# A change to a kernel

A Trainium2 kernel in raw Bass. Each change is traced through the code before it is run; then its result is given, and at the end why.

## The inputs

The reference program's inputs, by name, type and shape:

~~~text
x: float32 [32, 128, 128]
ctx_1024: float32 [32, 128, 128]
L0_attn_w_in: float32 [384, 128]
L0_attn_b_in: float32 [384]
L0_attn_w_out: float32 [128, 128]
L0_attn_b_out: float32 [128]
L0_xattn_wq: float32 [1024, 128]
L0_xattn_wk: float32 [1024, 128]
L0_xattn_wv: float32 [1024, 128]
L0_xattn_wo: float32 [128, 1024]
L0_ffn_up: float32 [8, 256, 128]
L0_ffn_gate: float32 [8, 256, 128]
L0_ffn_down: float32 [8, 128, 256]
L0_ffn_router: float32 [8, 128]
L0_ffn_w_up_s: float32 [256, 128]
L0_ffn_w_gate_s: float32 [256, 128]
L0_ffn_w_down_s: float32 [128, 256]
~~~

## The kernel

This version passes the check below. Parts that the changes do not touch are left out, as marked.

~~~python
from contextlib import ExitStack
import concourse.bass as bass
from concourse import mybir
F32 = mybir.dt.float32
BF16 = mybir.dt.bfloat16
U32 = mybir.dt.uint32
ALU = mybir.AluOpType
ACT = mybir.ActivationFunctionType
AX = mybir.AxisListType
NB = 32
NH = 16
NE = 8
S_SELF = float(8.0 ** -0.5)
S_X = 0.125
CHUNKS = [19, 13]
DEPTH = 4
SINP = [0, 0, 0, 0]
LEAD = {"A": 1.3, "B1": -2.5, "B2": -1, "C": -1.2, "D": 0, "E": 0.15, "F": 0, "tile": 2.4, "rate": 0.5}
TILES = [n + 7 for n in CHUNKS]
NT = sum(TILES)
def on(*args, **kw):
    return args, kw
def op_activation(e, *x, **k):
    return e.activation(*x, **k)
def op_bn_aggr(e, *x, **k):
    return e.bn_aggr(*x, **k)
def op_bn_stats(e, *x, **k):
    return e.bn_stats(*x, **k)
def op_matmul(e, *x, **k):
    return e.matmul(*x, **k)
def op_max(e, *x, **k):
    return e.max(*x, **k)
def op_max_index(e, *x, **k):
    return e.max_index(*x, **k)
def op_memset(e, *x, **k):
    return e.memset(*x, **k)
def op_reciprocal(e, *x, **k):
    return e.reciprocal(*x, **k)
def op_scalar_tensor_tensor(e, *x, **k):
    return e.scalar_tensor_tensor(*x, **k)
def op_tensor_copy(e, *x, **k):
    return e.tensor_copy(*x, **k)
def op_tensor_reduce(e, *x, **k):
    return e.tensor_reduce(*x, **k)
def op_tensor_scalar(e, *x, **k):
    return e.tensor_scalar(*x, **k)
def op_tensor_tensor(e, *x, **k):
    return e.tensor_tensor(*x, **k)
def op_transpose(e, *x, **k):
    return e.transpose(*x, **k)
def op_load_expert(e, at, index_g, index_d):
    at.append(e.value_load(index_g, min_val=0, max_val=7 * 512))
    at.append(e.value_load(index_d, min_val=0, max_val=7 * 256))
def op_matmul_expert(e, out, lhsT, table, at):
    return e.matmul(out, lhsT, table[:, bass.ds(at[0], 512)], start=True, stop=True)
def op_matmul_expert2(e, out, lhs, table, at):
    e.matmul(out, lhs[:, 0, :], table[:, bass.ds(at[1], 128)], start=True, stop=False)
    return e.matmul(out, lhs[:, 1, :], table[:, bass.ds(at[1] + 128, 128)], start=False, stop=True)
def op_dma_start(e, *x):
    return e.dma_start(*x)
def op_scatter(e, out, index, in_):
    return e.indirect_dma_start(out=out, out_offset=bass.IndirectOffsetOnAxis(ap=index, axis=0), in_=in_,
                                in_offset=None)
def op_gather(e, out, in_, index):
    return e.indirect_dma_start(out=out, out_offset=None, in_=in_,
                                in_offset=bass.IndirectOffsetOnAxis(ap=index, axis=0))
def size(ap):
    n = 1
    for k in ap.shape[1:]:
        n *= k
    return n
def pe_ns(fn, x, k):
# ... lines 73 to 80 left out
    if fn is op_transpose:
        return n * (0.84 if w.dtype == F32 else 0.42)
    ns = n / 2.4 * (4 if w.dtype == F32 else 1)
    return ns * {32: 0.35, 64: 0.63}.get(out.shape[0], 1)
def dve_ns(fn, x, k):
    n = max(size(a) for a in (*x[0:2], k.get("out"), k.get("in0")) if hasattr(a, "shape"))
    return (105 if fn is op_reciprocal else 65) + 1.05 * n
def act_ns(fn, x, k):
    return 53 + 0.83 * size(x[0]) + (93 if "accum_out" in k else 0) + (93 if "bias" in k else 0)
def pool_ns(fn, x, k):
    return 210 + (1.98 if size(x[0]) < 512 or x[-1] is ALU.add else 1.55) * size(x[0])
DMA_NS = 2400
def when(toks):
    t = 0
    for k in toks:
        if isinstance(k, Ring):
            s = k.next()
            t = max(t, when(s.free) if s else 1e9)
        elif isinstance(k, (list, set)) or (isinstance(k, tuple) and (not k or isinstance(k[0], tuple))):
            t = max(t, when(k))
        elif k:
            t = max(t, k[2])
    return t
class Queue:
    def __init__(self, sem, cost, lag):
        self.sem, self.n, self.ops, self.seen, self.cost, self.lag, self.clock = sem, 0, [], {}, cost, lag, 0
    def wait(self, *toks):
        for t in toks:
            if t is None:
                continue
            if isinstance(t, list):
                self.wait(*t)
                continue
            sem, val, _ = t
            if self.seen.get(id(sem), 0) < val:
                self.seen[id(sem)] = val
                self.ops.append(lambda e, sem=sem, val=val: e.wait_ge(sem, val))
    def do(self, fn, what, *toks, sig=True):
        self.wait(*toks)
        self.clock = max(self.clock, when(toks)) + self.cost(fn, *what)
        if not sig:
            self.ops.append(lambda e: fn(e, *what[0], **what[1]))
            return None
        self.n += 1
        self.ops.append(lambda e: fn(e, *what[0], **what[1]).then_inc(self.sem, 1))
        return (self.sem, self.n, self.clock + self.lag)
    def dma(self, stream, out, in_, *toks):
        return self.dma_by(op_dma_start, stream, on(out, in_), *toks)
    def dma_by(self, fn, stream, what, *toks):
        self.wait(*toks)
        stream[1] += 16
        self.clock = max(self.clock, when(toks)) + (450 if fn is op_dma_start else 1000)
        self.ops.append(lambda e: fn(e, *what[0]).then_inc(stream[0], 16))
        return (stream[0], stream[1], self.clock + DMA_NS)
class Slot:
    def __init__(self, ap, i):
        self.ap, self.i, self.free, self.held = ap, i, [], False
    def release(self, *toks):
        self.free = list(toks)
        self.held = False
class Ring:
    def __init__(self, aps):
        self.slots, self.at = [Slot(a, i) for i, a in enumerate(aps)], 0
    def next(self):
        n = len(self.slots)
        for i in range(n):
            s = self.slots[(self.at + i) % n]
            if not s.held:
                return s
        return None
    def take(self):
        s = self.next()
        assert s, f"all buffers are held: {self.slots[0].ap}"
        self.at = (s.i + 1) % len(self.slots)
        s.held = True
        return s, s.free
class Banks(Ring):
    def next(self):
        return min((s for s in self.slots if not s.held), key=lambda s: when(s.free), default=None)
def build(nc, A):
    ctx = ExitStack()
    with ctx:
        def sb(name, shape, dt=F32):
            return ctx.enter_context(nc.sbuf_tensor(name, shape, dt))
        def sem(name):
            return ctx.enter_context(nc.semaphore(name))
        def stream(name):
            return [sem(name), 0]
        pe, dve, act, pool, sp = (Queue(sem(f"q_{n}"), cost, lag) for n, cost, lag in (
            ("pe", pe_ns, 200), ("dve", dve_ns, 140), ("act", act_ns, 180), ("pool", pool_ns, 90), ("sp", None, 0)))
        P = ctx.enter_context(nc.psum_tensor("P", [128, 8, 512], F32))
        bank = [P[:, k, :] for k in range(8)]
        ps = Banks(bank)
        ident = sb("ident", [128, 128])
        identb = sb("identb", [128, 128], BF16)
        cos = sb("cos", [128, 128])
        sin = sb("sin", [128, 128])
        mask = sb("mask", [128, 128], BF16)
        iota = sb("iota", [128, 8])
# ... lines 180 to 184 left out
        OH = sb("OH", [128, NB, NE], BF16)
# ... lines 186 to 193 left out
        woutT = sb("woutT", [128, 128])
        wqT = sb("wqT", [128, 8, 128])
        wkT = sb("wkT", [128, 8, 128])
        wvT = sb("wvT", [128, 8, 128])
        woT = sb("woT", [128, 8, 128])
# ... lines 199 to 203 left out
        def staged(parts):
            s, free = stage.take()
            st = stage_stream[(stage.at - 1) % 4]
            for dst, src in parts:
                t = sp.dma(st, dst(s.ap), src, *free)
            return s, t
        stage_stream = [stream(f"d_st{i}") for i in range(4)]
        d_c = stream("d_c")
        for dst, src in ((ident, A["ident"]), (cos, A["cos"]), (sin, A["sin"]), (iota, A["iota"]),
                         (bqk, A["bqk"]), (bv, A["bvb"]),
                         (bo, A["bob"]), (steps, A["steps"]), (tri[:, :, :].rearrange("p a b -> p (a b)"), A["tri"])):
            t_c = sp.dma(d_c, dst[:, :], src)
        t_z = pool.do(op_memset, on(zero[:, :], 0.0))
        t_on = pool.do(op_memset, on(ones[:, :], 1.0))
        d_zero = stream("d_zero")
        t_idb = dve.do(op_tensor_copy, on(identb[:, :], ident[:, :]), t_c)
        t_nh = pool.do(op_memset, on(nhalf[:, :], -0.5))
        maskf, free = stage.take()
        st = stage_stream[(stage.at - 1) % 4]
        t = sp.dma(st, maskf.ap[:, 0, :], A["mask"])
        t_mask = dve.do(op_tensor_copy, on(mask[:, :], maskf.ap[:, 0, :]), t)
        maskf.release(t_mask)
        upf, free = stage.take()
        st = stage_stream[(stage.at - 1) % 4]
        t = sp.dma(st, upf.ap[:, 0, :], A["upper"])
        t_up = dve.do(op_tensor_copy, on(upper[:, :], upf.ap[:, 0, :]), t)
        upf.release(t_up)
        flip = [0]
        def evac(out, in_, *toks):
            flip[0] ^= 1
            if flip[0]:
                return dve.do(op_tensor_copy, on(out, in_), *toks)
            return act.do(op_activation, on(out, in_, ACT.Copy), *toks)
        def turn(s, t, n, outs, rows=128):
            done = []
            for b0 in range(0, n, 4):
                k = min(4, n - b0)
                p, pf = ps.take()
                for j in range(k):
                    tt = pe.do(op_transpose, on(p.ap[:, j * 128:j * 128 + rows],
                                                          s.ap[0:rows, b0 + j, :], ident[0:rows, 0:rows]),
                               t, t_c, *pf, sig=(j == k - 1))
                    pf = []
                ts = []
                for n_, (o, i) in enumerate(outs(b0, k, p.ap)):
                    if n_:
                        flip[0] ^= 1
                    ts.append(evac(o, i, tt))
                p.release(*ts)
                done += ts
                last = tt
            s.release(last)
            return done
        def v3(ap, k):
            return ap[:, 0:k * 128].rearrange("p (a n) -> p a n", a=k)
        W = {}
        def setup_a():
            s, t = staged([(lambda a: a[:, 0:3, :], A["L0_attn_w_in"].rearrange("(a p) d -> p a d", p=128)),
                           (lambda a: a[:, 3, :], A["L0_attn_w_out"])])
            W["a"] = turn(s, t, 4, lambda b0, k, p: [
                (winT[:, 0:256].rearrange("p (j d h) -> p j h d", j=2, d=8),
                 p[:, 0:256].rearrange("p (j h d) -> p j h d", j=2, d=8)),
                (winT[:, 256:384], p[:, 256:384]), (woutT[:, :], p[:, 384:512])])
            yield [ps]
            for name, dst in (("L0_xattn_wk", wkT), ("L0_xattn_wq", wqT)):
                src = A[name].rearrange("(t h f e) d -> h e f t d", t=8, h=2, e=2)
                s, t = staged([(lambda a, q=2 * h + e: a[32 * q:32 * q + 32, :, :], src[h, e])
                               for h in range(2) for e in range(2)])
                W[name] = turn(s, t, 8, lambda b0, k, p, dst=dst: [(dst[:, b0:b0 + 4, :], v3(p, 4))])
                yield [ps]
            s, t = staged([(lambda a: a[:, :, :], A["L0_xattn_wv"].rearrange("(t p) d -> p t d", p=128))])
            W["wv"] = turn(s, t, 8, lambda b0, k, p: [(wvT[:, b0:b0 + 4, :], v3(p, 4))])
            yield [ps]
            s, t = staged([(lambda a: a[:, :, :], A["L0_xattn_wo"].rearrange("o (t p) -> o t p", p=128))])
            W["wo"] = turn(s, t, 8, lambda b0, k, p: [(woT[:, b0:b0 + 4, :], v3(p, 4))])
            yield [ps]
        def setup_f():
# ... lines 281 to 283 left out
            W["f"] = []
            for half in range(2):
                for q, name in ((0, "L0_ffn_gate"), (1, "L0_ffn_up")):
                    src = A[name][4 * half:4 * half + 4].rearrange("e (t p) c -> p (e t) c", p=128)
                    s, t = staged([(lambda a: a[:, :, :], src)])
                    W["f"] += turn(s, t, 8, lambda b0, k, p, q=q, half=half: [
                        (wgu[:, 4 * half + b0 // 2:4 * half + b0 // 2 + 2, 256 * q:256 * q + 256],
                         p[:, :].rearrange("p (e n) -> p e n", e=2))])
                    yield [ps]
                src = A["L0_ffn_down"][4 * half:4 * half + 4].rearrange("e c (t h) -> c e t h", t=2)
                s, t = staged([(lambda a: a[:, :, :].rearrange("p (e t) h -> p e t h", t=2), src)])
                W["f"] += turn(s, t, 8, lambda b0, k, p, half=half: [
                    (wd[:, 4 * half + b0 // 2:4 * half + b0 // 2 + 2, :, :].rearrange("p e t n -> p (e t) n"), v3(p, 4))])
                yield [ps]
            s, t = staged([(lambda a: a[:, 0:2, :], A["L0_ffn_w_gate_s"].rearrange("(t p) c -> p t c", p=128)),
                           (lambda a: a[:, 2:4, :], A["L0_ffn_w_up_s"].rearrange("(t p) c -> p t c", p=128)),
                           (lambda a: a[:, 4:6, :], A["L0_ffn_w_down_s"].rearrange("c (t h) -> c t h", t=2))])
            def outs(b0, k, p):
                if b0 == 0:
                    return [(wgu[:, NE, :], p[:, :])]
                return [(wd[:, NE, :, :], v3(p, 2))]
            W["f"] += turn(s, t, 6, outs)
            yield ()
        xs = Ring([sb(f"x{i}", [128, 128]) for i in range(3)])
        d_x = [stream(f"d_x{i}") for i in range(3)]
        cs = Ring([sb(f"cx{i}", [128, 128]) for i in range(2)])
        d_cx = [stream(f"d_cx{i}") for i in range(2)]
        xab = Ring([sb(f"xab{i}", [128, 128]) for i in range(5)])
# ... lines 312 to 321 left out
        QS = Ring([sb(f"QS{i}", [75, NH, 128], BF16) for i in range(3)])
        KS = [sb(f"KS{i}", [75, NH, 128], BF16) for i in range(3)]
# ... lines 324 to 326 left out
        PS = Ring([sb(f"PS{i}", [128, 4, 128]) for i in range(4)])
# ... lines 328 to 335 left out
        t12 = Ring([sb(f"t12_{i}", [128, 4, 128]) for i in range(4)])
        rot = Ring([sb(f"rot{i}", [128, 2, 8, 128]) for i in range(2)])
        V = Ring([sb(f"V{i}", [128, NH, 64]) for i in range(2)])
        mxs = Ring([sb(f"mxs{i}", [128, 16]) for i in range(2)])
        mx = Ring([sb(f"mx{i}", [128, 16]) for i in range(8)])
        PX = Ring([sb(f"PX{i}", [128, 4, 128]) for i in range(3)])
        PT = Ring([sb(f"PT{i}", [128, 4, 128]) for i in range(3)])
# ... lines 343 to 375 left out
        def load(b, key, ring, st, name):
            s, free = ring.take()
            i = s.i
            loads[key, b] = (s, sp.dma(st[i], s.ap[:, :], A[name][b], *free))
        def norm(x_ap, out, *toks):
            s, free = st6.take()
            a = dve.do(op_bn_stats, on(s.ap[:, 0:6], x_ap), *toks, *free)
            a = dve.do(op_bn_aggr, on(s.ap[:, 6:8], s.ap[:, 0:6]), a)
            a = dve.do(op_tensor_scalar, on(s.ap[:, 8:9], s.ap[:, 7:8], 1e-5, None, ALU.add), a)
            a = pool.do(op_tensor_tensor, on(s.ap[:, 9:10], s.ap[:, 8:9], nhalf[:, :], ALU.pow), a, t_nh)
            yield a
            o, free = out
            a = dve.do(op_tensor_scalar, on(o, x_ap, s.ap[:, 6:7], s.ap[:, 9:10], ALU.subtract, ALU.mult),
                       a, *free)
            s.release(a)
            return a
        def transp(src, dst, toks, ring):
            p, pf = ring.take()
            a = pe.do(op_transpose, on(p.ap[:, 0:128], src, ident[:, :]), *toks, *pf)
            d, df = dst
            c = evac(d, p.ap[:, 0:128], a, *df)
            p.release(c)
            return a, c
        ST = {}
        passed = set()
        def stage_a(b):
# ... lines 402 to 447 left out
            K = KS[i]
            Z = A["z_qk"]
            ts = sp.dma(d_zs[b % 2], Z[b].rearrange("j m p t -> p j m t"), pt.ap[:, :, :, :], a)
            for g in range(3):
                for m in range(3):
                    sp.dma(d_sk[i], Q.ap[24 * g + 8 * m:24 * g + 8 * m + 8, :, :],
                           Z[b, 0, g].rearrange("(d h) t -> d h t", d=8), ts, *Qf)
                td = sp.dma(d_sk[i], K[24 * g:24 * g + 24, :, :],
                            Z[b, 1].rearrange("m (d h) t -> (m d) h t", d=8), ts, t_ks, *Qf)
            pt.release(ts)
            ST["A", b] = (xa, t2, vp, tv, Q, K, td)
        def stage_b1(b):
            xa, t2, vp, tv, Q, K, td = ST["A", b]
            yield [td, ps]
            m, mf = mxs.take()
            for g in range(4):
                p, pf = ps.take()
                for c in range(4):
                    h = 4 * g + c
                    t = pe.do(op_matmul, on(p.ap[:, c * 128:c * 128 + 128], Q.ap[0:72, h, :],
                                                           K[0:72, h, :], start=True, stop=True),
                              td, *pf, sig=(c == 3))
                    pf = []
                yield t
# ... lines 472 to 477 left out
            f = nmf[b % 2]
            a = dve.do(op_tensor_scalar, on(f[:, 0, :], m.ap[:, :], -1.0, None, ALU.mult), t, *nf)
            m.release(a)
            a = dve.do(op_tensor_copy, on(n.ap[:, 0, :], f[:, 0, :]), a)
            a = dve.do(op_tensor_tensor, on(f[:, 1, :], f[:, 0, :], n.ap[:, 0, :], ALU.subtract), a)
            a = dve.do(op_tensor_copy, on(n.ap[:, 1, :], f[:, 1, :]), a)
            a = dve.do(op_tensor_tensor, on(n.ap[:, 2, :], f[:, 1, :], n.ap[:, 1, :], ALU.subtract), a)
            yield [a, ps]
            p, pf = ps.take()
            pb = p.ap[0:48, 0:64].bitcast(BF16)
            a = pe.do(op_transpose, on(pb, n.ap[:, :, :].rearrange("p a h -> p (a h)"), identb[:, :]),
                      a, t_idb, *pf)
            c = act.do(op_activation, on(nmT[b % 2][:, :], pb, ACT.Copy), a, ST.get(("nmT", b % 2)))
            p.release(c)
            n.release(a)
            t = sp.dma(d_zn[b % 2], A["z_nm"][b], nmT[b % 2][:, :], c)
            tn = sp.dma(d_nm[b % 2], Q.ap[72:75, :, :], A["z_nm"][b].rearrange("(j h) t -> j h t", j=3), t)
            ST["nmT", b % 2] = t
            ST["B1", b] = tn
        def stage_b2(b):
            xa, t2, vp, tv, Q, K, td = ST["A", b]
            tn = ST["B1", b]
            yield [tn, ps]
            prev = []
            for g in range(4):
                p, pf = ps.take()
                for c in range(4):
                    h = 4 * g + c
                    t = pe.do(op_matmul, on(p.ap[:, c * 128:c * 128 + 128], K[0:75, h, :], Q.ap[0:75, h, :],
                                            start=True, stop=True), tn, *pf, sig=(c == 3))
                if g == 3:
                    Q.release(t)
                yield t
                s, sf = PS.take()
                te = act.do(op_activation, on(s.ap[:, :, :].rearrange("p h q -> p (h q)"), p.ap, ACT.Exp,
                                              scale=S_SELF), t, *sf)
                p.release(te)
                prev.append((s, te))
                yield [te, ps] if g == 3 else [ps]
            o, of = ps.take()
            for g in range(4):
                s, te = prev[g]
                for c in range(4):
                    h = 4 * g + c
                    tp = pe.do(op_matmul, on(o.ap[32 * c:32 * c + 32, g * 128:(g + 1) * 128], vp.ap[:, h, :],
                                             s.ap[:, c, :], start=True, stop=True), te, tv, *of, sig=(c == 3))
                s.release(tp)
            vp.release(tp)
            ot, otf = oT.take()
            c = act.do(op_activation, on(ot.ap[:, :], o.ap, ACT.Copy), tp, *otf)
            o.release(c)
            passed.add(("b2", b))
            yield [c, ps]
            p, pf = ps.take()
            for g in range(4):
                t = pe.do(op_transpose, on(p.ap[:, g * 128:g * 128 + 128], ot.ap[:, g * 128:g * 128 + 128],
                                                     ident[:, :]), c, *pf, sig=(g == 3))
                pf = []
            ot.release(t)
            pv = p.ap.rearrange("p (h d) -> p h d", h=NH)
            r, rf = rs.take()
            a = dve.do(op_reciprocal, on(r.ap[:, :].rearrange("p (h a) -> p h a", a=1), pv[:, :, 8:9]), t, *rf)
            n, nf = cn.take()
            a = dve.do(op_tensor_tensor, on(n.ap[:, :].rearrange("p (h d) -> p h d", h=NH), pv[:, :, 0:8],
                                                 r.ap[:, :].rearrange("p (h a) -> p h a", a=1).to_broadcast([128, NH, 8]),
                                                 ALU.mult), a, *nf)
            p.release(a)
            r.release(a)
            yield [a, ps]
            nt, ntf = cnT.take()
            tp, c = transp(n.ap[:, :], (nt.ap[:, :], ntf), [a], ps)
            n.release(tp)
            yield [c, ps]
            p, pf = ps.take()
            t = pe.do(op_matmul, on(p.ap[:, 0:128], nt.ap[:, :], woutT[:, :], start=True, stop=True), c, *pf)
            nt.release(t)
            x, xf = x1.take()
            a = dve.do(op_tensor_tensor, on(x.ap[:, :], p.ap[:, 0:128], xa.ap[:, :], ALU.add), t, t2, *xf)
            p.release(a)
            xa.release(a)
            yield a
            l, lf = lnr.take()
            tl = yield from norm(x.ap[:, :], (l.ap[:, :], lf), a)
            yield [tl, ps]
            ct, cf = cT.take()
            tp, c = transp(l.ap[:, :], (ct.ap[:, :], cf), [tl], ps)
            l.release(tp)
            ST["B", b] = (x, a, ct, c)
        def stage_c(b):
            if b + 1 < NB:
                load(b + 1, "c", cs, d_cx, "ctx_1024")
            cx, tcx = loads["c", b]
            yield [tcx, ps]
            xt, xf = cxT.take()
            tp, tk = transp(cx.ap[:, :], (xt.ap[:, :], xf), [tcx, t_c], ps)
            cx.release(tp)
            yield [tk, ps]
            R, Rf = rot.take()
            x, a, ct, tq = ST["B", b]
            tr = []
            for j, src, ts, w, name in ((1, xt, tk, wkT, "L0_xattn_wk"), (0, ct, tq, wqT, "L0_xattn_wq")):
                for half in range(2):
                    p, pf = ps.take()
                    for c in range(4):
                        t = pe.do(op_matmul, on(p.ap[:, c * 128:c * 128 + 128], w[:, 4 * half + c, :],
                                                src.ap[:, :], start=True, stop=True),
                                  ts, W[name], *pf, sig=(c == 3))
                        pf = []
                    if j == 0 and half == 1:
                        ct.release(t)
                    yield [t, t12]
                    T, Tf = t12.take()
                    r = R.ap[:, j, 4 * half:4 * half + 4, :]
                    a1 = dve.do(op_tensor_tensor, on(
                        r, p.ap.rearrange("p (c t) -> p c t", c=4),
                        cos[:, :].rearrange("p (a t) -> p a t", a=1).to_broadcast([128, 4, 128]), ALU.mult), t, *Rf)
                    yield a1
                    for q in range(4):
                        u = q ^ 1
                        t = act.do(op_activation, on(T.ap[32 * q:32 * q + 32, :, :].rearrange("p c t -> p (c t)"),
                                                     p.ap[32 * u:32 * u + 32, :], ACT.Copy), t, a1, *Tf, sig=(q == 3))
                    p.release(t)
                    yield t
                    t = (pool if SINP[2 * j + half] else dve).do(op_tensor_tensor, on(
                        T.ap[:, :, :], T.ap[:, :, :],
                        sin[:, :].rearrange("p (a t) -> p a t", a=1).to_broadcast([128, 4, 128]), ALU.mult), t)
                    yield t
                    t = pool.do(op_tensor_tensor, on(r, r, T.ap[:, :, :], ALU.add), t)
                    T.release(t)
                    tr.append(t)
                    yield [ps]
            v, vf = V.take()
            tv = []
            for half in range(2):
                p, pf = ps.take()
                t = pe.do(op_matmul, on(p.ap, xt.ap[:, :],
                                             wvT[:, 4 * half:4 * half + 4, :].rearrange("p a n -> p (a n)"),
                                             start=True, stop=True), W["wv"], *pf)
                yield t
                c = act.do(op_activation, on(v.ap[:, 8 * half:8 * half + 8, :].rearrange("p h d -> p (h d)"),
                                                  p.ap, ACT.Copy), t, *vf)
                p.release(c)
                tv.append(c)
                yield [ps]
            xt.release(t)
            ST["C", b] = (R, tr, v, tv)
        def stage_d(b):
            R, tr, v, tv = ST["C", b]
            x, tx1, _, _ = ST["B", b]
            yield [tr, ps]
            m, mf = mx.take()
            nb, nbf = mx.take()
            sm, smf = mx.take()
            ri, rif = mx.take()
            hist = {}
            outs = []
            for g in range(7):
                if g < 4:
                    p, pf = ps.take()
                    pe.do(op_matmul, on(p.ap.rearrange("p (c k) -> p c k", c=4), identb[:, :],
                                        mask[:, :].rearrange("p (a k) -> p a k", a=1).to_broadcast([128, 4, 128]),
                                        start=True, stop=False,
                                        skip_group_check=True), t_idb, t_mask, *pf, sig=False)
                    for c in range(4):
                        q = 4 * (g // 2) + c
                        lo = 64 * (g % 2)
                        t = pe.do(op_matmul, on(p.ap[:, c * 128:c * 128 + 128], R.ap[lo:lo + 64, 0, q, :],
                                                R.ap[lo:lo + 64, 1, q, :], start=False, stop=(c == 3),
                                                skip_group_check=True), tr, sig=(c == 3))
                    if g == 3:
                        R.release(t)
                yield [t, ps, oX] if g in (4, 6) else t
                if g < 4:
                    t = dve.do(op_tensor_reduce, on(m.ap[:, 4 * g:4 * g + 4],
                                                    p.ap.rearrange("p (h k) -> p h k", h=4), AX.X, ALU.max), t, *mf)
                    t = dve.do(op_tensor_scalar, on(nb.ap[:, 4 * g:4 * g + 4], m.ap[:, 4 * g:4 * g + 4], -S_X, None,
                                                    ALU.mult), t, *nbf)
                if 3 <= g and (g - 3) % 2:
                    k = g - 3
                    o, of = ps.take()
                    for c in range(4):
                        for u in range(2):
                            pt, to = hist[k - 1 + u]
                            h = 4 * (k - 1) + 2 * c + u
                            tp = pe.do(op_matmul, on(o.ap[64 * u:64 * u + 64, c * 128:c * 128 + 128], v.ap[:, h, :],
                                                     pt.ap[:, c, :], start=True, stop=True), to, tv, *of,
                                       sig=(c == 3 and u == 1))
                    hist[k][0].release(tp)
                    hist[k - 1][0].release(tp)
                    ox, oxf = oX.take()
                    to = evac(ox.ap[:, :, :].rearrange("p h q -> p (h q)"), o.ap, tp, *oxf)
                    o.release(to)
                    outs.append((ox, to))
                yield [t, hist[g - 2][1], ps, PT] if 2 <= g < 6 else t
                if g < 4:
                    e_, ef = PX.take()
                    for c in range(4):
                        h = 4 * g + c
                        te = act.do(op_activation, on(e_.ap[:, c, :], p.ap[:, c * 128:c * 128 + 128], ACT.Exp,
                                                      bias=nb.ap[:, h:h + 1], scale=S_X, accum_out=sm.ap[:, h:h + 1]),
                                    t, *ef, *smf)
                    p.release(te)
                    hist[g] = [e_, te]
                if 1 <= g < 5:
                    k = g - 1
                    e_, t1 = hist[k]
                    t1 = dve.do(op_reciprocal, on(ri.ap[:, 4 * k:4 * k + 4], sm.ap[:, 4 * k:4 * k + 4]), t1, *rif)
                    t1 = pool.do(op_tensor_tensor, on(
                        e_.ap[:, :, :], e_.ap[:, :, :],
                        ri.ap[:, 4 * k:4 * k + 4].rearrange("p (h a) -> p h a", a=1).to_broadcast([128, 4, 128]),
                        ALU.mult), t1)
                    hist[k] = [e_, t1]
                if 2 <= g < 6:
                    n, tn = hist[g - 2]
                    pp, pf = ps.take()
                    for c in range(4):
                        tn = pe.do(op_transpose, on(pp.ap[:, c * 128:c * 128 + 128], n.ap[:, c, :], ident[:, :]),
                                   tn, *pf, sig=(c == 3))
                    n.release(tn)
                    pt, ptf = PT.take()
                    tt = evac(pt.ap[:, :, :].rearrange("p h q -> p (h q)"), pp.ap, tn, *ptf)
                    pp.release(tt)
                    hist[g - 2] = [pt, tt]
                if g == 4:
                    passed.add(("d", b))
# ... lines 703 to 722 left out
        def stage_e(b):
# ... lines 724 to 734 left out
            ST["E", b] = (y, a, et, c)
        def gated(p, T, Tf, H, Hf, t):
            t = act.do(op_activation, on(T.ap[:, 0, :], p.ap[:, 0:256], ACT.Tanh, scale=0.5), t, *Tf)
            t = dve.do(op_scalar_tensor_tensor, on(out=T.ap[:, 1, :], in0=T.ap[:, 0, :], scalar=1.0,
                                                   in1=p.ap[:, 0:256], op0=ALU.add, op1=ALU.mult), t)
            t = dve.do(op_scalar_tensor_tensor, on(out=H.ap[:, :, :].rearrange("p a n -> p (a n)"), in0=T.ap[:, 1, :],
                                                   scalar=0.5, in1=p.ap[:, 256:512], op0=ALU.mult, op1=ALU.mult),
                       t, *Hf)
            p.release(t)
            T.release(t)
            return t
        def stage_f(b):
# ... lines 747 to 751 left out
            U = lgu[b % 2]
# ... lines 753 to 780 left out
        def dispatch(k):
# ... lines 782 to 829 left out
            for b in range(b0, b0 + n + 2):
# ... lines 831 to 833 left out
                if b >= b0 + 2:
                    c, r, tr = rows.pop(0)
                    yield [tr, d]
                    t = pool.dma_by(op_scatter, d_sc[r.i], on(A["z_xs"][k], pos[:, c:c + 1], r.ap[:, :]), tr, d, t_zero)
                    r.release(t)
                    ts.append(t)
                    yield [ers]
            ST["xs", k] = ts[-3:]
            ST["pos", k] = d
        def tile(k, j):
            r0 = 128 * (j - sum(TILES[:k]))
            yield [xst]
# ... lines 846 to 849 left out
            at = []
            pe.do(op_load_expert, on(at, exg[0:1, j:j + 1], exd[0:1, j:j + 1]), ST["ex", k], sig=False)
            xt, xtf = xsT.take()
            tp, t = transp(x.ap[:, :], (xt.ap[:, :], xtf), [t], ps)
            x.release(tp)
            yield [t, ps, hb, th]
            p, pf = ps.take()
            t = pe.do(op_matmul_expert, on(p.ap, xt.ap[:, :], wguf, at), t, *pf)
            xt.release(t)
            T, Tf = th.take()
            H, Hf = hb.take()
            t = gated(p, T, Tf, H, Hf, t)
            yield [t, ps, hT]
            p, pf = ps.take()
            for c in range(2):
                t = pe.do(op_transpose, on(p.ap[:, c * 128:c * 128 + 128], H.ap[:, c, :], ident[:, :]), t, *pf,
                          sig=(c == 1))
            H.release(t)
            G, Gf = hT.take()
            t = evac(G.ap[:, :, :].rearrange("p a n -> p (a n)"), p.ap[:, 0:256], t, *Gf)
            p.release(t)
            yield [t, ps, yst]
# ... lines 872 to 875 left out
            i = y.i
            t = evac(y.ap[:, :], p.ap[:, 0:128], t, *yf)
            p.release(t)
            t = sp.dma(d_yst[i], A["z_ys"][k][r0:r0 + 128, :], y.ap[:, :], t)
            y.release(t)
            ST.setdefault(("ys", k), []).append(t)
        def collect(k):
            b0, n = sum(CHUNKS[:k]), CHUNKS[k]
            got = []
            for b in range(b0, b0 + n + 2):
                if b < b0 + n:
                    yield [yg, ST["ys", k][-3:]]
                    y, yf = yg.take()
                    got.append((b, y, pool.dma_by(op_gather, d_yg[y.i], on(y.ap[:, :], A["z_ys"][k], pos[:, b:b + 1]),
                                                  ST["pos", k], ST["ys", k][-3:], *yf)))
                if b >= b0 + 2:
                    c, y, t = got.pop(0)
                    yield t
                    o, of = xo.take()
                    a = dve.do(op_tensor_tensor, on(o.ap[:, :], y.ap[:, :], xsum[:, c, :], ALU.add), t, ST["F", c],
                               *of)
                    y.release(a)
                    o.release(sp.dma(d_o[o.i], A["out"][c], o.ap[:, :], a))
        def run(g):
            for _ in g:
                pass
        load(0, "x", xs, d_x, "x")
        run(setup_a())
        load(0, "c", cs, d_cx, "ctx_1024")
        for k, n in enumerate(TILES):
            t_zero = sp.dma(d_zero, A["z_xs"][k].rearrange("(j p) d -> p j d", p=128),
                            zero[:, :].rearrange("p (a d) -> p a d", a=1).to_broadcast([128, n, 128]), t_z)
        jobs = {("setup", 0): (0, setup_f, (), [])}
        for b in range(NB):
            jobs["A", b] = (b + LEAD["A"], stage_a, (b,), [("a", b - 1), ("b2", b - 3)])
            jobs["B1", b] = (b + LEAD["B1"], stage_b1, (b,), [("A", b), ("B1", b - 1)])
            jobs["B2", b] = (b + LEAD["B2"], stage_b2, (b,), [("B1", b), ("b2", b - 1), ("C", b - 3), ("D", b - 4)])
            jobs["C", b] = (b + LEAD["C"], stage_c, (b,), [("B2", b), ("C", b - 1), ("D", b - 2)])
            jobs["D", b] = (b + LEAD["D"], stage_d, (b,), [("C", b), ("d", b - 1), ("setup", 0)])
            jobs["E", b] = (b + LEAD["E"], stage_e, (b,), [("D", b), ("E", b - 1), ("F", b - 2)])
            jobs["F", b] = (b + LEAD["F"], stage_f, (b,), [("E", b), ("F", b - 1)])
        for k, n in enumerate(CHUNKS):
            b0, t0, T = sum(CHUNKS[:k]), sum(TILES[:k]), TILES[k]
            jobs["dispatch", k] = (b0 + n, dispatch, (k,), [("F", b0 + n - 1), ("collect", k - 1)])
            for j in range(T):
                jobs["tile", t0 + j] = (b0 + n + LEAD["tile"] + LEAD["rate"] * j, tile, (k, t0 + j),
                                        [("dispatch", k), ("tile", t0 + j - DEPTH)])
            jobs["collect", k] = (b0 + n + 12, collect, (k,), [("tile", t0 + T - 1 - u) for u in range(DEPTH)])
        todo, live = list(jobs), []
        while todo or live:
            for j in list(todo):
                prio, f, args, before = jobs[j]
                if all(q[1] < 0 or q in passed for q in before):
                    live.append([(), prio, j, f(*args)])
                    todo.remove(j)
            live.sort(key=lambda v: (max(when([v[0]]) - pe.clock, 0), v[1], v[2]))
            v = live[0]
            assert when([v[0]]) < 1e9, [u[2] for u in live]
            try:
                v[0] = next(v[3])
            except StopIteration:
                live.pop(0)
                passed.add(v[2])
        for st in d_o:
            sp.wait((st[0], st[1], 0))
        block = ctx.enter_context(nc.Block())
        for name, q in (("sync", sp), ("tensor", pe), ("vector", dve), ("scalar", act), ("gpsimd", pool)):
            def body(eng, q=q):
                for op in q.ops:
                    op(eng)
            {"sync": block.sync, "tensor": block.tensor, "vector": block.vector, "scalar": block.scalar,
             "gpsimd": block.gpsimd}[name](body)
_INS = ['x', 'ctx_1024', 'L0_attn_w_in', 'L0_attn_b_in', 'L0_attn_w_out', 'L0_attn_b_out', 'L0_xattn_wq',
        'L0_xattn_wk', 'L0_xattn_wv', 'L0_xattn_wo', 'L0_ffn_up', 'L0_ffn_gate', 'L0_ffn_down', 'L0_ffn_router',
        'L0_ffn_w_up_s', 'L0_ffn_w_gate_s', 'L0_ffn_w_down_s']
def kernel(**inputs):
# ... lines 952 to 955 left out
    freqs = (f(1.0) / f(10000.0) ** (np.arange(0, 64, 2, dtype=f) / f(64))).astype(f)
    ang = np.arange(128, dtype=f)[:, None] * freqs[None, :]
    c, s = np.cos(ang).astype(f).T, np.sin(ang).astype(f).T
    i, j = np.arange(128)[:, None], np.arange(128)[None, :]
    band = np.where((j <= i) & (j >= i - 32), f(0), f(-1e30)).astype(f)
    arrays = {n: np.ascontiguousarray(inputs[n]) for n in _INS}
    arrays["ident"] = np.eye(128, dtype=f)
    arrays["cos"] = np.concatenate([c] * 4)
    arrays["sin"] = np.concatenate([-s, s, -s, s])
    arrays["mask"] = band
    arrays["iota"] = np.tile(np.arange(8, dtype=f), (128, 1))
    arrays["steps"] = np.tile(np.arange(32, dtype=f) * f(128), (128, 1))
    arrays["tri"] = np.tile(np.tril(np.ones((8, 8), f), -1).reshape(1, 64), (128, 1))
# ... lines 969 to 974 left out
    A = {n: nc.dram_tensor(f"in_{n}", a.shape, mybir.dt.from_np(a.dtype), kind="ExternalInput").ap()
         for n, a in arrays.items()}
    A["out"] = nc.dram_tensor("out_0", (32, 128, 128), F32, kind="ExternalOutput").ap()
    A["z_qk"] = nc.dram_tensor("z_qk", (32, 2, 3, 128, 128), BF16, kind="Internal").ap()
    A["z_nm"] = nc.dram_tensor("z_nm", (32, 48, 128), BF16, kind="Internal").ap()
    A["z_e"] = nc.dram_tensor("z_e", (32, 128, 128), F32, kind="Internal").ap()
    A["z_xs"] = [nc.dram_tensor(f"z_xs{i}", (n * 128, 128), F32, kind="Internal").ap() for i, n in enumerate(TILES)]
    A["z_ys"] = [nc.dram_tensor(f"z_ys{i}", (n * 128, 128), F32, kind="Internal").ap() for i, n in enumerate(TILES)]
# ... lines 983 to 986 left out
~~~

## The check

Each version is built for the chip and then run in the instruction-level simulator with its race detector on. The run must end, and the outputs must be finite and agree with the reference within bounds. A version can fail by a data race, a semaphore race, a deadlock, NaN or inf, wrong values, a read of memory that it has not written, or a refusal by the build. The simulator fills memory that was never written with NaN and refuses most reads of bytes that still belong to an earlier tile.

## Change 1, to the kernel above

~~~diff
--- before.py
+++ after.py
@@ -12,10 +12,10 @@
 NE = 8
 S_SELF = float(8.0 ** -0.5)
 S_X = 0.125
-CHUNKS = [19, 13]
-DEPTH = 4
-SINP = [0, 0, 0, 0]
-LEAD = {"A": 1.3, "B1": -2.5, "B2": -1, "C": -1.2, "D": 0, "E": 0.15, "F": 0, "tile": 2.4, "rate": 0.5}
+CHUNKS = [20, 12]
+DEPTH = 6
+SINP = [0, 1, 0, 0]
+LEAD = {"A": -0.7, "B1": -2.5, "B2": 0.75, "C": 0.4, "R": [-1.35, -0.2, -1.2, -1.2], "D": -2.6, "E": -2.25, "F": 1.15, "tile": 2.4, "rate": 0.425}
 TILES = [n + 7 for n in CHUNKS]
 NT = sum(TILES)
 def on(*args, **kw):
@@ -228,10 +228,8 @@
         t = sp.dma(st, upf.ap[:, 0, :], A["upper"])
         t_up = dve.do(op_tensor_copy, on(upper[:, :], upf.ap[:, 0, :]), t)
         upf.release(t_up)
-        flip = [0]
         def evac(out, in_, *toks):
-            flip[0] ^= 1
-            if flip[0]:
+            if dve.clock <= act.clock:
                 return dve.do(op_tensor_copy, on(out, in_), *toks)
             return act.do(op_activation, on(out, in_, ACT.Copy), *toks)
         def turn(s, t, n, outs, rows=128):
@@ -245,10 +243,11 @@
                                t, t_c, *pf, sig=(j == k - 1))
                     pf = []
                 ts = []
-                for n_, (o, i) in enumerate(outs(b0, k, p.ap)):
-                    if n_:
-                        flip[0] ^= 1
-                    ts.append(evac(o, i, tt))
+                for o, i in outs(b0, k, p.ap):
+                    if ts:
+                        ts = [dve.do(op_tensor_copy, on(o, i), tt, ts)]
+                    else:
+                        ts = [evac(o, i, tt)]
                 p.release(*ts)
                 done += ts
                 last = tt
@@ -524,7 +523,7 @@
                 s.release(tp)
             vp.release(tp)
             ot, otf = oT.take()
-            c = act.do(op_activation, on(ot.ap[:, :], o.ap, ACT.Copy), tp, *otf)
+            c = evac(ot.ap[:, :], o.ap, tp, *otf)
             o.release(c)
             passed.add(("b2", b))
             yield [c, ps]
@@ -572,57 +571,63 @@
             tp, tk = transp(cx.ap[:, :], (xt.ap[:, :], xf), [tcx, t_c], ps)
             cx.release(tp)
             yield [tk, ps]
-            R, Rf = rot.take()
-            x, a, ct, tq = ST["B", b]
-            tr = []
-            for j, src, ts, w, name in ((1, xt, tk, wkT, "L0_xattn_wk"), (0, ct, tq, wqT, "L0_xattn_wq")):
-                for half in range(2):
-                    p, pf = ps.take()
-                    for c in range(4):
-                        t = pe.do(op_matmul, on(p.ap[:, c * 128:c * 128 + 128], w[:, 4 * half + c, :],
-                                                src.ap[:, :], start=True, stop=True),
-                                  ts, W[name], *pf, sig=(c == 3))
-                        pf = []
-                    if j == 0 and half == 1:
-                        ct.release(t)
-                    yield [t, t12]
-                    T, Tf = t12.take()
-                    r = R.ap[:, j, 4 * half:4 * half + 4, :]
-                    a1 = dve.do(op_tensor_tensor, on(
-                        r, p.ap.rearrange("p (c t) -> p c t", c=4),
-                        cos[:, :].rearrange("p (a t) -> p a t", a=1).to_broadcast([128, 4, 128]), ALU.mult), t, *Rf)
-                    yield a1
-                    for q in range(4):
-                        u = q ^ 1
-                        t = act.do(op_activation, on(T.ap[32 * q:32 * q + 32, :, :].rearrange("p c t -> p (c t)"),
-                                                     p.ap[32 * u:32 * u + 32, :], ACT.Copy), t, a1, *Tf, sig=(q == 3))
-                    p.release(t)
-                    yield t
-                    t = (pool if SINP[2 * j + half] else dve).do(op_tensor_tensor, on(
-                        T.ap[:, :, :], T.ap[:, :, :],
-                        sin[:, :].rearrange("p (a t) -> p a t", a=1).to_broadcast([128, 4, 128]), ALU.mult), t)
-                    yield t
-                    t = pool.do(op_tensor_tensor, on(r, r, T.ap[:, :, :], ALU.add), t)
-                    T.release(t)
-                    tr.append(t)
-                    yield [ps]
+            ST["cx", b] = (xt, tk)
             v, vf = V.take()
             tv = []
             for half in range(2):
                 p, pf = ps.take()
                 t = pe.do(op_matmul, on(p.ap, xt.ap[:, :],
                                              wvT[:, 4 * half:4 * half + 4, :].rearrange("p a n -> p (a n)"),
-                                             start=True, stop=True), W["wv"], *pf)
+                                             start=True, stop=True), tk, W["wv"], *pf)
                 yield t
-                c = act.do(op_activation, on(v.ap[:, 8 * half:8 * half + 8, :].rearrange("p h d -> p (h d)"),
-                                                  p.ap, ACT.Copy), t, *vf)
+                c = evac(v.ap[:, 8 * half:8 * half + 8, :].rearrange("p h d -> p (h d)"), p.ap, t, *vf)
                 p.release(c)
                 tv.append(c)
                 yield [ps]
-            xt.release(t)
-            ST["C", b] = (R, tr, v, tv)
+            ST["C", b] = (v, tv, t)
+        def stage_r(i):
+            b, j, half = i // 4, 1 - i % 4 // 2, i % 2
+            if j:
+                src, ts = ST["cx", b]
+                w, name = wkT, "L0_xattn_wk"
+            else:
+                _, _, src, ts = ST["B", b]
+                w, name = wqT, "L0_xattn_wq"
+            yield [ts, ps, rot] if i % 4 == 0 else [ts, ps]
+            if i % 4 == 0:
+                ST["rot", b] = (*rot.take(), [])
+            R, Rf, tr = ST["rot", b]
+            p, pf = ps.take()
+            for c in range(4):
+                t = pe.do(op_matmul, on(p.ap[:, c * 128:c * 128 + 128], w[:, 4 * half + c, :],
+                                        src.ap[:, :], start=True, stop=True),
+                          ts, W[name], *pf, sig=(c == 3))
+            if half == 1:
+                src.release(t, ST["C", b][2] if j else None)
+            passed.add(("r", i))
+            yield t
+            r = R.ap[:, j, 4 * half:4 * half + 4, :]
+            a1 = dve.do(op_tensor_tensor, on(
+                r, p.ap.rearrange("p (c t) -> p c t", c=4),
+                cos[:, :].rearrange("p (a t) -> p a t", a=1).to_broadcast([128, 4, 128]), ALU.mult), t, *Rf)
+            yield [a1, t12]
+            T, Tf = t12.take()
+            for q in range(4):
+                u = q ^ 1
+                t = act.do(op_activation, on(T.ap[32 * q:32 * q + 32, :, :].rearrange("p c t -> p (c t)"),
+                                             p.ap[32 * u:32 * u + 32, :], ACT.Copy), t, a1, *Tf, sig=(q == 3))
+            p.release(t)
+            yield t
+            t = (pool if SINP[i % 4] else dve).do(op_tensor_tensor, on(
+                T.ap[:, :, :], T.ap[:, :, :],
+                sin[:, :].rearrange("p (a t) -> p a t", a=1).to_broadcast([128, 4, 128]), ALU.mult), t)
+            yield t
+            t = pool.do(op_tensor_tensor, on(r, r, T.ap[:, :, :], ALU.add), t)
+            T.release(t)
+            tr.append(t)
         def stage_d(b):
-            R, tr, v, tv = ST["C", b]
+            v, tv, _ = ST["C", b]
+            R, _, tr = ST["rot", b]
             x, tx1, _, _ = ST["B", b]
             yield [tr, ps]
             m, mf = mx.take()
@@ -909,9 +914,13 @@
         for b in range(NB):
             jobs["A", b] = (b + LEAD["A"], stage_a, (b,), [("a", b - 1), ("b2", b - 3)])
             jobs["B1", b] = (b + LEAD["B1"], stage_b1, (b,), [("A", b), ("B1", b - 1)])
-            jobs["B2", b] = (b + LEAD["B2"], stage_b2, (b,), [("B1", b), ("b2", b - 1), ("C", b - 3), ("D", b - 4)])
-            jobs["C", b] = (b + LEAD["C"], stage_c, (b,), [("B2", b), ("C", b - 1), ("D", b - 2)])
-            jobs["D", b] = (b + LEAD["D"], stage_d, (b,), [("C", b), ("d", b - 1), ("setup", 0)])
+            jobs["B2", b] = (b + LEAD["B2"], stage_b2, (b,), [("B1", b), ("b2", b - 1), ("R", 4 * b - 9), ("D", b - 4)])
+            jobs["C", b] = (b + LEAD["C"], stage_c, (b,), [("C", b - 1), ("r", 4 * b - 7), ("D", b - 2)])
+            for i in range(4):
+                jobs["R", 4 * b + i] = (b + LEAD["R"][i], stage_r, (4 * b + i,),
+                                        [("B2" if i > 1 else "C", b), ("r", 4 * b + i - 1), ("d", b - 2)])
+            jobs["D", b] = (b + LEAD["D"], stage_d, (b,), [("C", b), *(("R", 4 * b + i) for i in range(4)), ("d", b - 1),
+                                                           ("setup", 0)])
             jobs["E", b] = (b + LEAD["E"], stage_e, (b,), [("D", b), ("E", b - 1), ("F", b - 2)])
             jobs["F", b] = (b + LEAD["F"], stage_f, (b,), [("E", b), ("F", b - 1)])
         for k, n in enumerate(CHUNKS):
~~~

### Trace

1. The diff in order.
   - Constants: CHUNKS [20, 12], DEPTH 6, SINP [0,1,0,0], new LEAD with a list under "R".
   - `evac`: picks DVE or ACT by build-time clocks; `flip` is gone.
   - `turn`: later copies of one bank go to DVE, chained on the previous copy.
   - `stage_b2`: the `ot` copy uses `evac`.
   - `stage_c`: keeps only context transpose and V. The new `stage_r` does one of four rotation pieces (`rot`, `t12`, one bank).
   - `stage_d`: unpacks new tuples.
   - Jobs: "R" jobs, and changed prerequisites for B2, C and D.

2. Chunks. TILES was [26, 20] and becomes [27, 19]; NT stays 46. DRAM `z_xs` and `z_ys` are sized from TILES, and the 27 tiles of a chunk fit the 32 columns of `steps`. The rest of dispatch is left out and is not judged.

3. `turn` with three outs, setup_a. Could DVE and ACT read one PSUM bank at once, which the Trainium skill's PSUM page calls a collision for any two engines on one bank and quadrant? First copy: `evac(o, i, tt)`, perhaps ACT. Second: `dve.do(op_tensor_copy, on(o, i), tt, ts)` waits on the first. The third waits on the second. The list argument is legal, because `wait` recurses into lists. Only the last token stays in `ts`, and it follows both earlier copies through the chain, so `p.release(*ts)` and `done` cover every read and write. No overlap is left.

4. Other `evac` uses. `c = evac(ot.ap[:, :], o.ap, tp, *otf)` waits on the PE token and the slot's old reader. The following transposes wait on `c`, whichever engine made it. For V, half 0 may be ACT and half 1 DVE; each has its own bank, both wait on `*vf`, and `tv` keeps both tokens. The PV matmul waits on `tv`.

5. Index arithmetic in `stage_r`: `1 - i % 4 // 2` gives j = 1,1,0,0 and half = 0,1,0,1 for i%4 = 0..3. At i=0: b=0, `wkT`, source `ST["cx", 0]`, stored by C(0), which is a prerequisite. At i=2: `ST["B", 0]`, prerequisite B2(0). At i=66: b=16, j=0, half=0. At i=127: b=31, j=0, half=1. The read of ST before the first yield happens when the generator is first advanced, after those jobs passed. `ST["rot", b]` is made at i%4==0, before ("r", 4b) passes, so siblings find it.

6. `rot` has 2 slots. R(4b) requires ("d", b-2), and "d" is added at g == 4, after `R.release(t)` at g == 3. At b=2 slot 0 is free with D(0)'s PE token in `Rf`; all four pieces pass `*Rf` to their first DVE write. At b=31 the same holds against 29. `free` was captured at the take, and a later release rebinds the slot's list rather than changing it. Both the WAR and the slot count hold.

7. `src.release(t, ST["C", b][2] if j else None)`. Does None break anything? `wait` skips None and `when` treats it as false. For j=1, ("r", 4b+1) follows both K pieces, and the third element of `ST["C", b]` is the last V matmul, so every reader of `xt` is covered. For j=0 the second Q piece releases `ct`; the first Q piece's matmuls come earlier on PE, where matmuls complete in program order.

8. Ring capacities. C(b) needs ("r", 4b-7), which is piece 1 of b-2 (b=2 gives 1; b=31 gives 117). So `cxT` may hold b-1 and b together, where one slot sufficed before. The declaration of `cxT` is left out; two slots are needed. B2(b) needs ("R", 4b-9), piece 3 of b-3 (b=3 gives 3), the same three-deep bound on `cT` as C(b-3) gave. V has 2 slots and C still requires D(b-2). `mx` has 8, with two D jobs at four each, and D(b) still follows C(b) and therefore D(b-2). `cs`: C(b) loads b+1 after C(b-1) finished, so two slots suffice.

9. PSUM data inside a piece. PE writes four column blocks after `*pf`. DVE reads the bank in a1. The first ACT copy waits on a1, so the two readers do not overlap. `p.release(t)` carries the ACT token, which follows a1. Could banks run out? A piece holding a bank asks next for `t12`; in the printed code `t12` holders need only their own tokens to finish, so no circle closes there.

10. SINP[1] = 1: for i%4 == 1 the pool multiplies T by `sin`. Operands are SBUF, legal for GpSimd. Who orders `sin`'s DMA for pool? DVE waited on `t_c` (full count of d_c) at `identb`; a1 is later on DVE, ACT waits on a1, pool waits on ACT. The add then reads `r`, written by a1: same chain. Between the two pool instructions the second waits on the first's token, as the Trainium skill's GPSIMD page asks where cores could differ. `T.release(t)` is the add, the last reader.

11. The prerequisite C → B2 was removed. Does anything in C read B2's result? Its body reads `loads`, `tk` and `wvT` only, and `tk` is now passed to the V matmuls. D reads `ST["B", b]`, guarded by R(4b+2). D waits on all four R jobs to finish, so `tr` has four tokens before `yield [tr, ps]`. Negative indices are skipped by `q[1] < 0`. The order C, R, D and B2 on older R is acyclic.

12. DEPTH 6. Tile j follows j-6, and collect waits for the last six, which through the chain covers all. Collect uses `ST["ys", k][-3:]`, and that length did not change. Whether three stores cover all streams depends on `yst`'s size, which is left out, but the printed end of a tile issues evac, store and release without a yield, so depth does not reorder slots there. The printed yields name `hb`, `th`, `hT`, `yst`, `xst`; the guard of `xsT` is in left-out lines. PE may keep 12 loaded index values instead of 8; the Trainium skill does not give a register limit.

13. Weighing. No printed line gives a race or a missing token. The residual risks are the unseen size of `cxT`, the unseen guard of `xsT`, and register pressure from six live tiles. The riskiest new access is the pool multiply and add on T and `r`, closed by the ACT copy's wait on `a1` and the pool's wait on that copy. The forecast is that the check will be passed.

Verdict before the run: it passes the check (chance of passing: 79 in 100).

### Result

The version passed the check.

## Why change 1 passed

A near version failed with a data race:

~~~text
RaceCondition: Single-core race (core 0)
WRITE(cxT1) without proper synchronization with prior op READ(cxT1) which is PE instruction #82, but this WRITE is only synchronized with PE instructions through #73.
Prior Instruction I-1322 :  PE Matmult wait:S[q_act]>=9 out=[dt.float32@P_set+3072:[[4096, 128], [1, 512]]] in=[dt.float32@wvT_set:[[1024, 128], [1, 512]], dt.float32@cxT1_set:[[128, 128], [1, 128]]] start_tensor_calc=True stop_tensor_calc=True tile_size=(128, 128) tile_position=(0, 0)  update:S[q_pe]++1
[cut]
~~~

From that version to this one (the hunks that bear on the fault; 4 others are left out):

~~~diff
--- before.py
+++ after.py
@@ -580,8 +579,7 @@
                 t = pe.do(op_matmul, on(p.ap, xt.ap[:, :],
                                              wvT[:, 4 * half:4 * half + 4, :].rearrange("p a n -> p (a n)"),
-                                             start=True, stop=True), W["wv"], *pf)
+                                             start=True, stop=True), tk, W["wv"], *pf)
                 yield t
-                c = act.do(op_activation, on(v.ap[:, 8 * half:8 * half + 8, :].rearrange("p h d -> p (h d)"),
-                                                  p.ap, ACT.Copy), t, *vf)
+                c = evac(v.ap[:, 8 * half:8 * half + 8, :].rearrange("p h d -> p (h d)"), p.ap, t, *vf)
                 p.release(c)
                 tv.append(c)
~~~

The easiest place to break is the V product in `stage_c`. In the kernel before the change, the K matmuls stood first and took `ts`, which is `tk` for K, so the PE queue had already waited for the copy that fills `cxT`. The change moves those matmuls to `stage_r`, so the V matmul becomes the first reader of `xt`. `yield [tk, ps]` only steers the build-time scheduler and emits no wait. The line that keeps it right is `start=True, stop=True), tk, W["wv"], *pf)`.

The near version has only `W["wv"], *pf` there. Its message names that matmul: it reads `wvT` and `cxT1`, is PE instruction #82 and waits on `S[q_act]>=9`. The write to `cxT1` is ordered with PE only through #73. The only write to `cxT` in the printed code is the `transp` copy, which waits on its own transpose. A write ordered with PE only through #73 therefore has its transpose ahead of #82 in the PE queue, so it is the copy that fills the buffer for this matmul, and the matmul could read before the copy landed. `cxT1` is likely the slot's first use, at b=1. The rule comes from the code and the message: `Queue.wait` emits semaphore waits for tokens passed to `do`, and a yield passes none. The later release of `xt` is covered in the passing version by `ST["C", b][2]` and by the last K piece's token.

The trace in hindsight. The forecast was right. Step 11 decided it: it notes that `tk` is now passed to the V matmuls, but never says that the removed K matmuls had carried that wait. Step 13 then ranks the pool access on T and `r` as riskiest, though the near version broke at the V read.

Step 11, "reads `loads`, `tk` and `wvT` only", is false: the body also reads `cx`, `xt`, `ident`, `t_c` and `W["wv"]`, none of them a B2 result. The other numbers recount correctly.

Steps 2, 8 and 12 leaned on left-out lines (dispatch, `cxT`, `yst`, `xsT`). The pass settles `cxT` depth, live tiles and the 12 index values for the check; a chip run is not run.

To carry over. When a stage is split and the matmuls that first read a buffer move out, check that the reader left behind passes the buffer's write token to its own queue; a token in a build-time `yield` adds no wait.
